# A change to a kernel

A Trainium2 kernel in Tile for eight cores. Each change is traced through the code before it is run; then its result is given, and at the end why.

## The inputs

From the reference program:

~~~python
kernel_name = 'mk_seq_postln_d1_jaxref_r4_756a73'
~~~

The reference program's inputs, by name, type and shape, before any split over the cores:

~~~text
L0_attn_batch: bfloat16 [16, 1024, 256]
L0_attn_W_qkv: bfloat16 [256, 768]
L0_attn_u_qkv: bfloat16 [768]
L0_attn_sigma_qkv: bfloat16 [1]
L0_attn_W_proj: bfloat16 [256, 256]
L0_attn_u_proj: bfloat16 [256]
L0_attn_sigma_proj: bfloat16 [1]
L0_ffn_weight_fp8: bfloat16 [256, 256]
L0_ffn_bias: bfloat16 [256]
L0_ffn_input_scale: bfloat16 [1]
L0_ffn_weight_scale: bfloat16 [1]
~~~

## The kernel

This version passes the check below.

~~~python
import numpy as np
import concourse.bass as bass
from concourse import mybir
from concourse.libnrt import PhysicalAddress, get_dma_mask_from_physical, logical_to_physical_core_id
F32 = mybir.dt.float32
BF16 = mybir.dt.bfloat16
I32 = mybir.dt.int32
ALU = mybir.AluOpType
ACTF = mybir.ActivationFunctionType
P = 128
D = 256
HEADS = 16
SEQ = 1024
NB = 2
NT = SEQ // P
EPS = 1e-5
CHUNKS = [(0, 0, 4), (0, 4, 4), (1, 0, 4), (1, 4, 3), (1, 7, 1)]
BANK = 512
def input_shard_spec():
    return {"L0_attn_batch": (("core_a", "core_b", "hbm"), None, None)}
def super_units(heads, qt0, nqt):
    units = []
    for i in range(0, len(heads), 2):
        pair = heads[i:i + 2]
        stream = []
        for h in pair:
            stream += [(h, kt, qt0 + j) for kt in range(qt0) for j in range(nqt)]
        rows = [[(h, qt0 + j, qt0 + q) for q in range(j, nqt)] for j in range(nqt) for h in pair]
        if nqt == 4:
            rows = rows[0:2] + [rows[2] + rows[6], rows[3] + rows[7], rows[4] + rows[5]]
        elif nqt == 3:
            rows = [rows[0] + rows[4], rows[1] + rows[5], rows[2] + rows[3]]
        for row in rows:
            stream += row
        assert len(stream) % 4 == 0
        for c in range(0, len(stream), 4):
            segs = []
            for h, kt, qt in stream[c:c + 4]:
                if segs and segs[-1][0] == h and segs[-1][1] == kt and segs[-1][2] + segs[-1][3] == qt:
                    segs[-1][3] += 1
                else:
                    segs.append([h, kt, qt, 1])
            units.append(segs)
    return units
def kernel(tc, ins, outs):
    nc = tc.nc
    x = ins["L0_attn_batch"]
    out = outs[0]
    par_np = np.zeros((P, 8), np.float32)
    for p in range(P):
        par_np[p, p // 16] = 1.0
    par_d = nc.inline_tensor(par_np, name="par_c")
    import contextlib
    with contextlib.ExitStack() as st:
        cpool = st.enter_context(tc.tile_pool(name="const", bufs=1))
        work = st.enter_context(tc.tile_pool(name="work", bufs=2))
        ppool = st.enter_context(tc.tile_pool(name="pp", bufs=6))
        spsum = st.enter_context(tc.tile_pool(name="spsum", bufs=1, space=bass.MemoryType.PSUM))
        mpsum = st.enter_context(tc.tile_pool(name="mpsum", bufs=3, space=bass.MemoryType.PSUM))
        xs = cpool.tile([P, NB * NT, D], BF16, name="xs")
        ident = cpool.tile([P, P], BF16, name="ident")
        par = cpool.tile([P, 8], F32, name="par")
        wqkv = cpool.tile([P, 2, 3 * D], BF16, name="wqkv")
        uq = cpool.tile([P, 3 * D], BF16, name="uq")
        wp = cpool.tile([P, 2, D], BF16, name="wp")
        up = cpool.tile([P, D], BF16, name="up")
        wf = cpool.tile([P, 2, D], BF16, name="wf")
        bias = cpool.tile([P, D], BF16, name="bias")
        scal = cpool.tile([P, 4], BF16, name="scal")
        xsrc = x.rearrange("b (t p) d -> p (b t) d", p=P)
        wsrc = ins["L0_attn_W_qkv"].rearrange("(c p) d -> p c d", p=P)
        nc.sync.dma_start(out=xs[:, 0:4, :], in_=xsrc[:, 0:4, :])
        nc.scalar.dma_start(out=uq[:], in_=ins["L0_attn_u_qkv"][:].partition_broadcast(P))
        nc.sync.dma_start(out=wqkv[:, 0, :], in_=wsrc[:, 0, :])
        nc.scalar.dma_start(out=wqkv[:, 1, :], in_=wsrc[:, 1, :])
        nc.sync.dma_start(out=par[:], in_=par_d[:, :])
        nc.sync.dma_start(out=scal[:, 0:1], in_=ins["L0_attn_sigma_qkv"][:].partition_broadcast(P))
        nc.gpsimd.memset(ident[:], 1.0)
        nc.gpsimd.affine_select(out=ident[:], in_=ident[:], pattern=[[1, P]], compare_op=ALU.is_equal, fill=0.0,
                                base=0, channel_multiplier=-1)
        warm = cpool.tile([P, 1], F32, name="warm")
        nc.vector.memset(warm[:], 0.0)
        nc.scalar.activation(warm[:], warm[:], ACTF.Exp)
        ones = cpool.tile([P, P], F32, name="ones")
        nc.vector.memset(ones[:], 1.0)
        nc.sync.dma_start(out=xs[:, 4:8, :], in_=xsrc[:, 4:8, :])
        nc.sync.dma_start(out=wp[:], in_=ins["L0_attn_W_proj"].rearrange("(c p) d -> p c d", p=P))
        nc.sync.dma_start(out=up[:], in_=ins["L0_attn_u_proj"][:].partition_broadcast(P))
        nc.sync.dma_start(out=scal[:, 1:2], in_=ins["L0_attn_sigma_proj"][:].partition_broadcast(P))
        nc.sync.dma_start(out=scal[:, 2:3], in_=ins["L0_ffn_input_scale"][:].partition_broadcast(P))
        nc.sync.dma_start(out=scal[:, 3:4], in_=ins["L0_ffn_weight_scale"][:].partition_broadcast(P))
        nc.sync.dma_start(out=wf[:], in_=ins["L0_ffn_weight_fp8"].rearrange("(c p) d -> p c d", p=P))
        nc.sync.dma_start(out=bias[:], in_=ins["L0_ffn_bias"][:].partition_broadcast(P))
        nc.sync.dma_start(out=xs[:, 8:16, :], in_=xsrc[:, 8:16, :])
        half = cpool.tile([P, 4], F32, name="half")
        nc.gpsimd.memset(half[:], 0.5)
        mhalf = cpool.tile([P, 4], F32, name="mhalf")
        nc.gpsimd.memset(mhalf[:], -0.5)
        xT = cpool.tile([P, 2, NB * SEQ], BF16, name="xT")
        qT = cpool.tile([P, 2, NB * SEQ], BF16, name="qT")
        kT = [cpool.tile([P, 2, NB * SEQ], BF16, name=f"kT{i}") for i in range(8)]
        v17 = cpool.tile([P, NB * NT, HEADS, 17], BF16, name="v17")
        nc.gpsimd.memset(v17[:, :, :, 16:17], 1.0)
        osb = cpool.tile([P, NB * NT, D], BF16, name="osb")
        every = nc.dram_tensor("every", [P, 7, NB * NT, D], BF16)
        def sigma(w, u, ncols, nm, pool, tag, act):
            wu = cpool.tile([P, 2], F32, name=f"wu_{nm}")
            for c in range(2):
                junk = work.tile([P, 3 * D], BF16, tag="junk", name="junk")
                nc.vector.scalar_tensor_tensor(
                    out=junk[:, :ncols], in0=w[:, c, :], scalar=1.0, in1=u[:],
                    op0=ALU.mult, op1=ALU.mult, accum_out=wu[:, c:c + 1])
            wub = cpool.tile([P, 2], BF16, name=f"wub_{nm}")
            nc.vector.tensor_copy(wub[:], wu[:])
            yield 2, 1.0, True
            nch = ncols // P
            ps = pool.tile([P, 512], F32, tag=tag, name="sig_ps")
            for j in range(nch):
                for c in range(2):
                    nc.tensor.matmul(ps[:, j:j + 1], lhsT=w[:, c, j * P:(j + 1) * P], rhs=wub[:, c:c + 1],
                                     start=(c == 0), stop=(c == 1))
            sq = cpool.tile([P, 2], F32, name=f"sq_{nm}")
            rsb = cpool.tile([P, 8], F32, name=f"rsb_{nm}")
            nc.vector.scalar_tensor_tensor(
                out=rsb[:, 6:8], in0=wub[:], scalar=1.0, in1=wub[:],
                op0=ALU.mult, op1=ALU.mult, accum_out=sq[:, 1:2])
            if act:
                nc.scalar.activation(rsb[:, :nch], ps[:, :nch], ACTF.Square, accum_out=sq[:, 0:1])
            else:
                nc.vector.tensor_copy(rsb[:, :nch], ps[:, :nch])
                nc.vector.scalar_tensor_tensor(
                    out=rsb[:, :nch], in0=rsb[:, :nch], scalar=1.0, in1=rsb[:, :nch],
                    op0=ALU.mult, op1=ALU.mult, accum_out=sq[:, 0:1])
            yield 1, 0.3, True
            tot = pool.tile([P, 512], F32, tag=tag, name="sig_tot")
            nc.tensor.matmul(tot[:, 0:2], lhsT=ones[:], rhs=sq[:], start=True, stop=True)
            r = cpool.tile([P, 1], F32, name=f"r_{nm}")
            nc.vector.reciprocal(r[:], tot[:, 0:1])
            ratio = cpool.tile([P, 1], F32, name=f"ratio_{nm}")
            nc.vector.tensor_tensor(ratio[:], tot[:, 1:2], r[:], op=ALU.mult)
            rat[nm] = ratio
            yield 1, 0.3
        rat = {}
        def k_mm(blk, g, pool, tag):
            tok = slice(blk * 512, (blk + 1) * 512)
            kp = pool.tile([P, 512], F32, tag=tag, name="k_ps")
            for h in range(2):
                nc.tensor.matmul(kp[:], lhsT=wqkv[:, h, D + g * P:D + (g + 1) * P], rhs=xT[:, h, tok],
                                 start=(h == 0), stop=(h == 1))
            kf = work.tile([P, 512], BF16, tag="kf", name="kf", bufs=3)
            return kp, kf
        def k_mask(blk, g, kf, which):
            tok = slice(blk * 512, (blk + 1) * 512)
            for a in which:
                nc.vector.tensor_scalar(kT[a][:, g, tok], kf[:], par[:, a:a + 1], None, op0=ALU.mult)
        def q_mm(blk, g, pool, tag):
            tok = slice(blk * 512, (blk + 1) * 512)
            qp = pool.tile([P, 512], F32, tag=tag, name="q_ps")
            for h in range(2):
                nc.tensor.matmul(qp[:], lhsT=wqkv[:, h, g * P:(g + 1) * P], rhs=xT[:, h, tok],
                                 start=(h == 0), stop=(h == 1))
            return qp
        def q_ev(blk, g, qp):
            tok = slice(blk * 512, (blk + 1) * 512)
            nc.vector.tensor_scalar(qT[:, g, tok], qp[:], qsc[:], None, op0=ALU.mult)
        def v_part(blk, tt, pool, tag, act):
            t0 = blk * 4
            vp = pool.tile([P, 2, D], F32, tag=tag, name="v_ps")
            for t in range(2):
                a = (t0 + tt * 2 + t) * P
                for h in range(2):
                    nc.tensor.matmul(vp[:, t, :], lhsT=xT[:, h, a:a + P], rhs=wqkv[:, h, 2 * D:3 * D],
                                     start=(h == 0), stop=(h == 1))
            o, i = (v17[:, t0 + tt * 2:t0 + tt * 2 + 2, :, 0:16], vp[:].rearrange("p t (h e) -> p t h e", h=HEADS))
            if act:
                nc.scalar.activation(o, i, ACTF.Copy)
            else:
                nc.vector.tensor_copy(o, i)
        def kq_gen(blk, g):
            kp, kf = k_mm(blk, g, mpsum, "m")
            nc.vector.tensor_copy(kf[:], kp[:])
            yield 1, 0.65
            for a in range(0, 8, 2):
                k_mask(blk, g, kf, (a, a + 1))
                yield 0, 0.5, a == 6
            q_ev(blk, g, q_mm(blk, g, mpsum, "m"))
            yield 1, 0.65, True
        def qkv_gen(blk):
            t0 = blk * 4
            tok = slice(blk * 512, (blk + 1) * 512)
            tp = mpsum.tile([P, 2, 512], BF16, tag="m", name="xt_ps")
            for h in range(2):
                for t in range(4):
                    nc.tensor.transpose(tp[:, h, t * P:(t + 1) * P], xs[:, t0 + t, h * P:(h + 1) * P], ident[:])
            for h in range(2):
                nc.vector.tensor_copy(xT[:, h, tok], tp[:, h, :])
            yield 2, 1.2, True
            for g in range(2):
                yield from kq_gen(blk, g)
            for tt in range(2):
                v_part(blk, tt, mpsum, "m", False)
                yield 1, 0.6, True
        M_ALL = {mybir.EngineType.PE, mybir.EngineType.Activation, mybir.EngineType.DVE}
        order = st.enter_context(tc.manual_schedule(engines=M_ALL))
        xt_a = spsum.tile([P, 3, 512], F32, tag="s0", name="xt_a")
        xt_b = spsum.tile([P, 2, 512], F32, tag="s1", name="xt_b")
        for h, tpp in enumerate((xt_a, xt_b)):
            tv = tpp[:, 0, :].bitcast(BF16)
            for t in range(4):
                nc.tensor.transpose(tv[:, t * P:(t + 1) * P], xs[:, t, h * P:(h + 1) * P], ident[:])
            if h == 0:
                nc.vector.tensor_copy(xT[:, h, 0:512], tv[:, 0:512])
            else:
                nc.scalar.activation(xT[:, h, 0:512], tv[:, 0:512], ACTF.Copy)
        sg = sigma(wqkv, uq, 3 * D, "qkv", mpsum, "m", True)
        kp0, kf0 = k_mm(0, 0, mpsum, "m")
        nc.scalar.activation(kf0[:], kp0[:], ACTF.Copy)
        next(sg)
        qp0 = xt_a[:, 1, :]
        for h in range(2):
            nc.tensor.matmul(qp0, lhsT=wqkv[:, h, 0:P], rhs=xT[:, h, 0:512], start=(h == 0), stop=(h == 1))
        next(sg)
        v_part(0, 0, mpsum, "m", True)
        v_part(0, 1, mpsum, "m", True)
        k_mask(0, 0, kf0, (0, 1, 2, 3, 4))
        next(sg)
        sig2 = cpool.tile([P, 1], F32, name="sig2")
        qsc = cpool.tile([P, 1], F32, name="qsc")
        nc.gpsimd.tensor_tensor(sig2[:], scal[:, 0:1], scal[:, 0:1], op=ALU.mult)
        nc.vector.scalar_tensor_tensor(out=qsc[:], in0=rat["qkv"][:], scalar=0.25, in1=sig2[:], op0=ALU.mult, op1=ALU.mult)
        nc.vector.tensor_scalar(qT[:, 0, 0:256], qp0[:, 0:256], qsc[:], None, op0=ALU.mult)
        nc.scalar.activation(qT[:, 0, 256:512], qp0[:, 256:512], ACTF.Copy, scale=qsc[:])
        k_mask(0, 0, kf0, (5, 6, 7))
        def rest0():
            yield from kq_gen(0, 1)
        s12 = cpool.tile([P, 1], F32, name="s12")
        sc_f = cpool.tile([P, 4], F32, name="sc_f")
        inv_is = cpool.tile([P, 1], F32, name="inv_is")
        eps2 = cpool.tile([P, 1], F32, name="eps2")
        bias_z = cpool.tile([P, D], F32, name="bias_z")
        wfT = cpool.tile([P, 2, D], BF16, name="wfT")
        fsc = sc_f[:, 3:4]
        def prep():
            yield from sigma(wp, up, D, "proj", mpsum, "m", False)
            nc.vector.tensor_copy(sc_f[:], scal[:])
            r12 = cpool.tile([P, 1], F32, name="r12")
            root = cpool.tile([P, 1], F32, name="root12")
            nc.vector.tensor_tensor(r12[:], rat["qkv"][:], rat["proj"][:], op=ALU.mult)
            nc.gpsimd.tensor_tensor(root[:], r12[:], half[:, 0:1], op=ALU.pow)
            yield 1, 0.2
            nc.vector.scalar_tensor_tensor(out=s12[:], in0=root[:], scalar=sc_f[:, 0:1], in1=sc_f[:, 1:2], op0=ALU.mult, op1=ALU.mult)
            ais = cpool.tile([P, 1], F32, name="ais")
            nc.vector.scalar_tensor_tensor(out=ais[:], in0=sc_f[:, 2:3], scalar=-1.0, in1=sc_f[:, 2:3], op0=ALU.mult, op1=ALU.max)
            nc.vector.reciprocal(inv_is[:], ais[:])
            nc.vector.scalar_tensor_tensor(out=eps2[:], in0=inv_is[:], scalar=EPS, in1=inv_is[:], op0=ALU.mult, op1=ALU.mult)
            nc.vector.tensor_scalar(bias_z[:], bias[:], inv_is[:], None, op0=ALU.mult)
            yield 0, 0.6, True
            wft_ps = mpsum.tile([P, 2, D], BF16, tag="m", name="wft_ps")
            for i in range(2):
                for o in range(2):
                    nc.tensor.transpose(wft_ps[:, i, o * P:(o + 1) * P], wf[:, o, i * P:(i + 1) * P], ident[:])
            nc.vector.tensor_copy(wfT[:], wft_ps[:])
            yield 1, 0.4
        class Chunk:
            pass
        def make_chunk(ci, b, qt0, nqt):
            ch = Chunk()
            ch.ci, ch.b, ch.qt0, ch.nqt = ci, b, qt0, nqt
            ch.attn = work.tile([P, 4, D], BF16, tag="attn", name="attn")
            hgs = [(0, 0), (0, 1), (1, 0), (1, 1)]
            per = max(1, min(4, 512 // (nqt * 4 * 17)))
            ch.supers = [hgs[i:i + per] for i in range(0, 4, per)]
            ch.units = []
            ch.avt = {}
            ch.left = {}
            for si, sup in enumerate(ch.supers):
                heads = [(g, a) for (g, sh) in sup for a in range(4 * sh, 4 * sh + 4)]
                us = super_units(heads, qt0, nqt)
                ch.units += [(si, u) for u in us]
                ch.left[si] = len(us)
            return ch
        class Grp:
            pass
        def emit_qk(G):
            ch = G.ch
            G.s_ps = spsum.tile([P, G.cap, 512], F32, tag="s%d" % (3 - G.cap), name="s_ps")
            for i, (si, segs) in enumerate(G.us):
                c0 = 0
                for ((g, a), kt, qlo, nq) in segs:
                    ktok = ch.b * SEQ + kt * P
                    qtok = ch.b * SEQ + qlo * P
                    nc.tensor.matmul(G.s_ps[:, i, c0:c0 + nq * P], lhsT=kT[a][:, g, ktok:ktok + P],
                                     rhs=qT[:, g, qtok:qtok + nq * P], start=True, stop=True)
                    c0 += nq * P
        def emit_exp(G):
            n = len(G.us)
            p_sb = ppool.tile([P, 3, 512], BF16, tag="p", name="p_sb")
            G.p_sb = p_sb
            nc.scalar.activation(p_sb[:, 0:n, :], G.s_ps[:, 0:n, :], ACTF.Exp)
            pos = []
            for i, (si, segs) in enumerate(G.us):
                c0 = 4 * i
                for (h, kt, qlo, nq) in segs:
                    if kt == qlo:
                        pos.append(c0)
                    c0 += nq
            pv = p_sb[:].rearrange("p c (j w) -> p (c j) w", w=P)
            while pos:
                n = 1
                if len(pos) > 1:
                    d = pos[1] - pos[0]
                    while n < len(pos) and pos[n] - pos[n - 1] == d:
                        n += 1
                v = pv[:, pos[0]:pos[n - 1] + 1:d, :] if n > 1 else pv[:, pos[0]:pos[0] + 1, :]
                nc.gpsimd.affine_select(out=v, in_=v, pattern=[[0, n], [1, P]],
                                        compare_op=ALU.is_ge, fill=0.0, base=0, channel_multiplier=-1)
                pos = pos[n:]
        def emit_av(G):
            ch = G.ch
            nqt, qt0, b = ch.nqt, ch.qt0, ch.b
            attn_v = ch.attn[:].rearrange("p t (g s x e) -> p t g s x e", g=2, s=2, x=4)
            done = 0.0
            for i, (si, segs) in enumerate(G.us):
                first = si not in ch.avt
                if first:
                    ch.avt[si] = mpsum.tile([P, nqt, len(ch.supers[si]), 4, 17], F32, tag="m", name="av_ps")
                av = ch.avt[si]
                ch.left[si] -= 1
                c0 = 0
                for bi, ((g, a), kt, qlo, nq) in enumerate(segs):
                    gi = ch.supers[si].index((g, a // 4))
                    for j in range(nq):
                        last = ch.left[si] == 0 and bi == len(segs) - 1 and j == nq - 1
                        nc.tensor.matmul(
                            av[:, qlo + j - qt0, gi, a % 4, :], lhsT=G.p_sb[:, i, c0:c0 + P],
                            rhs=v17[:, b * NT + kt, 8 * g + a, :],
                            start=first, stop=last, skip_group_check=True)
                        first = False
                        c0 += P
                if ch.left[si] == 0:
                    ng = len(ch.supers[si])
                    rec = work.tile([P, 64], F32, tag="rec", name="rec", bufs=4)
                    rv = rec[:, :nqt * ng * 4].rearrange("p (t g r) -> p t g r", t=nqt, g=ng)
                    for gj, (gg, ss) in enumerate(ch.supers[si]):
                        nc.vector.reciprocal(rv[:, :, gj, :], av[:, :, gj, :, 16])
                        nc.vector.tensor_tensor(
                            attn_v[:, 0:nqt, gg, ss, :, :], av[:, :, gj, :, 0:16],
                            rv[:, :, gj, :].unsqueeze(3).to_broadcast([P, nqt, 4, 16]), op=ALU.mult)
                        done += 0.2 + 0.09 * nqt
            return done
        def post(ci, b, qt0, nqt, attn):
            t0 = b * NT + qt0
            aT_ps = mpsum.tile([P, 2, 512], BF16, tag="m", name="aT_ps")
            for h in range(2):
                for t in range(nqt):
                    nc.tensor.transpose(aT_ps[:, h, t * P:(t + 1) * P], attn[:, t, h * P:(h + 1) * P], ident[:])
            aT = work.tile([P, 2, 512], BF16, tag="aT", name="aT")
            nc.vector.tensor_copy(aT[:, :, :nqt * P], aT_ps[:, :, :nqt * P])
            yield 2, 0.28 * nqt, True
            y = work.tile([P, 4, D], F32, tag="y", name="y")
            mv = work.tile([P, 4, 2], F32, tag="mv", name="mv")
            rstd = work.tile([P, 4], F32, tag="rstd", name="rstd")
            x1 = work.tile([P, 4, D], F32, tag="x1", name="x1")
            def norm_stats(src, eps, extra):
                bss = []
                for t in range(nqt):
                    bs = work.tile([P, 6], F32, tag="bs", name="bs", bufs=6)
                    nc.vector.bn_stats(out=bs[:], in_=src[:, t, :])
                    bss.append(bs)
                    if t < nqt - 1:
                        yield 0, 0.4
                for t in range(nqt):
                    nc.vector.bn_aggr(out=mv[:, t, :], in_=bss[t][:])
                nc.vector.tensor_scalar(rstd[:, :nqt], mv[:, :nqt, 1], eps, None, op0=ALU.add)
                nc.gpsimd.tensor_tensor(rstd[:, :nqt], rstd[:, :nqt], mhalf[:, :nqt], op=ALU.pow)
                yield 2, 0.6
                if extra:
                    nc.vector.tensor_scalar(rstd[:, :nqt], rstd[:, :nqt], inv_is[:], None, op0=ALU.mult)
            for tt in range(0, nqt, 2):
                n = min(2, nqt - tt)
                pj = mpsum.tile([P, 2, D], F32, tag="m", name="pj")
                for t in range(n):
                    for h in range(2):
                        nc.tensor.matmul(pj[:, t, :], lhsT=aT[:, h, (tt + t) * P:(tt + t + 1) * P], rhs=wp[:, h, :],
                                         start=(h == 0), stop=(h == 1))
                nc.vector.scalar_tensor_tensor(
                    out=y[:, tt:tt + n, :], in0=pj[:, :n, :], scalar=s12[:], in1=xs[:, t0 + tt:t0 + tt + n, :],
                    op0=ALU.mult, op1=ALU.add)
                yield 1, 0.33 * n, tt + 2 < nqt
            yield from norm_stats(y, EPS, True)
            xq = work.tile([P, 4, D], BF16, tag="xq", name="xq")
            pairs = [slice(t, min(t + 2, nqt)) for t in range(0, nqt, 2)]
            mags = [work.tile([P, 2, D], F32, tag="mag", name="mag") for _ in pairs]
            rqs = [work.tile([P, 2, D], F32, tag="rq", name="rq") for _ in pairs]
            for t in range(nqt):
                nc.vector.tensor_scalar(x1[:, t, :], y[:, t, :], mv[:, t, 0:1], rstd[:, t:t + 1],
                                        op0=ALU.subtract, op1=ALU.mult)
                if t % 2 == 1:
                    yield 0, 0.5
            for ts, mag in zip(pairs, mags):
                nn = ts.stop - ts.start
                nc.vector.tensor_scalar(mag[:, :nn, :].bitcast(I32), x1[:, ts, :].bitcast(I32), 0x7F800000, 0x00400000,
                                        op0=ALU.bitwise_and, op1=ALU.bitwise_or)
            yield 0, 0.7
            for ts, mag in zip(pairs, mags):
                nn = ts.stop - ts.start
                nc.vector.tensor_scalar(mag[:, :nn, :], mag[:, :nn, :], float(2 ** 20), 1.5 * 2 ** 14,
                                        op0=ALU.mult, op1=ALU.max)
            yield 0, 0.7
            for ts, mag, rq in zip(pairs, mags, rqs):
                nn = ts.stop - ts.start
                nc.vector.tensor_tensor(rq[:, :nn, :], x1[:, ts, :], mag[:, :nn, :], op=ALU.add)
                yield 0, 0.33 * nn
            for i, (ts, mag, rq) in enumerate(zip(pairs, mags, rqs)):
                nn = ts.stop - ts.start
                nc.vector.tensor_tensor(xq[:, ts, :], rq[:, :nn, :], mag[:, :nn, :], op=ALU.subtract)
                yield (2, 0.33 * nn, True) if i == len(pairs) - 1 else (0, 0.33 * nn)
            qT_ps = mpsum.tile([P, 2, 512], BF16, tag="m", name="qT_ps")
            for h in range(2):
                for t in range(nqt):
                    nc.tensor.transpose(qT_ps[:, h, t * P:(t + 1) * P], xq[:, t, h * P:(h + 1) * P], ident[:])
            xqT = work.tile([P, 2, 512], BF16, tag="xqT", name="xqT")
            nc.vector.tensor_scalar(xqT[:, :, :nqt * P], qT_ps[:, :, :nqt * P], 448.0, -448.0, op0=ALU.min, op1=ALU.max)
            for t in range(nqt):
                nc.gpsimd.tensor_tensor(x1[:, t, :], x1[:, t, :], bias_z[:], op=ALU.add)
            yield 2, 0.28 * nqt, True
            for tt in range(0, nqt, 2):
                n = min(2, nqt - tt)
                fp = mpsum.tile([P, 2, D], F32, tag="m", name="fp")
                for t in range(n):
                    for h in range(2):
                        nc.tensor.matmul(fp[:, t, :], lhsT=xqT[:, h, (tt + t) * P:(tt + t + 1) * P], rhs=wfT[:, h, :],
                                         start=(h == 0), stop=(h == 1))
                nc.vector.scalar_tensor_tensor(
                    out=y[:, tt:tt + n, :], in0=fp[:, :n, :], scalar=fsc, in1=x1[:, tt:tt + n, :],
                    op0=ALU.mult, op1=ALU.add)
                yield 1, 0.33 * n, tt + 2 < nqt
            yield from norm_stats(y, eps2[:], False)
            for t in range(nqt):
                nc.vector.tensor_scalar(osb[:, t0 + t, :], y[:, t, :], mv[:, t, 0:1], rstd[:, t:t + 1],
                                        op0=ALU.subtract, op1=ALU.mult)
            exchange(ci, b, qt0, nqt)
        outv = out.rearrange("(r b) (t p) d -> r b p t d", r=8, p=P)
        with tc.collective(replica_groups=[list(range(8))], shared_outs=[every[:]], sems=len(CHUNKS)) as cc:
            def exchange(ci, b, qt0, nqt):
                t0 = b * NT + qt0
                sl = slice(t0, t0 + nqt)
                for arm in tc.SwitchCoreId([mybir.EngineType.Pool, mybir.EngineType.SP], n=128):
                    rank = arm.logical % 8
                    base = arm.logical - rank
                    root = PhysicalAddress.from_phys(logical_to_physical_core_id(base, arm.node_id_4), node_id=arm.node_id_4)
                    if rank:
                        cc.remote_dma(every[:, rank - 1, sl, :], osb[:, sl, :], remote_sem=cc.sems[ci], pid=root.pnc,
                                      routing_id=root.rid, dma_engine_mask=get_dma_mask_from_physical(arm.pa.phys, root.phys))
                    else:
                        cc.wait_entry_barrier(synchronizes=[every[:]])
                        total = sum(bin(get_dma_mask_from_physical(
                            logical_to_physical_core_id(base + r, arm.node_id_4), root.phys)).count("1") for r in range(1, 8))
                        cc.wait_inc(cc.sems[ci], total, acquire=[every[:, :, sl, :]])
                        nc.sync.dma_start(out=outv[0, b, :, qt0:qt0 + nqt, :], in_=osb[:, sl, :])
                        for r in range(1, 8):
                            nc.sync.dma_start(out=outv[r, b, :, qt0:qt0 + nqt, :], in_=every[:, r - 1, sl, :])
            chunks = {}
            fill = []
            names = {}
            now = [0]
            def add(name, gen, pe=True):
                ent = [gen, now[0], name, pe]
                fill.append(ent)
                names[name] = ent
            budget = [0.0]
            pes = [0]
            def step(ent):
                try:
                    y_ = next(ent[0])
                    ent[1] = now[0] + y_[0]
                    ent[3] = len(y_) > 2 and y_[2]
                    budget[0] -= y_[1]
                    return True
                except StopIteration:
                    fill.remove(ent)
                    names.pop(ent[2], None)
                    return False
            def run_fill(width):
                budget[0] = min(budget[0] + width * 0.00075, 1.3)
                pes[0] = 1
                while budget[0] > 0:
                    for ent in list(fill):
                        if ent[1] <= now[0] and (pes[0] or not ent[3]):
                            pes[0] -= 1 if ent[3] else 0
                            step(ent)
                            break
                    else:
                        return
            def drain(name):
                while name in names:
                    step(names[name])
            seq = []
            for ci, (b, qt0, nqt) in enumerate(CHUNKS):
                chunks[ci] = ch = make_chunk(ci, b, qt0, nqt)
                for u in ch.units:
                    if seq and seq[-1].ch is ch and len(seq[-1].us) < seq[-1].cap:
                        seq[-1].us.append(u)
                    else:
                        G = Grp()
                        G.ch, G.us, G.cap = ch, [u], 2 if len(seq) % 2 else 3
                        seq.append(G)
            need = {1: "qkv1", 2: "qkv2", 3: "qkv3"}
            def qk(i):
                if i >= len(seq):
                    return
                G = seq[i]
                if G is not seq[0] and G.ch is not seq[i - 1].ch and G.ch.ci in need:
                    drain(need[G.ch.ci])
                if G.ch.ci == 0 and any(u[0] > 1 for u in G.us):
                    drain("rest0")
                emit_qk(G)
            add("rest0", rest0())
            add("qkv1", qkv_gen(1))
            add("prep", prep(), False)
            add("qkv2", qkv_gen(2))
            add("qkv3", qkv_gen(3))
            LAG = 2
            av_done = [0]
            def av_step(j):
                budget[0] -= emit_av(seq[j])
                pch = seq[j].ch
                if j + 1 < len(seq) and seq[j + 1].ch is not pch:
                    add(f"post{pch.ci}", post(pch.ci, pch.b, pch.qt0, pch.nqt, pch.attn))
                    fill.insert(sum(e[2].startswith("post") for e in fill[:-1]), fill.pop())
            qk(0)
            qk(1)
            for i, G in enumerate(seq):
                now[0] = i
                emit_exp(G)
                if i == 0:
                    run_fill(1536)
                qk(i + 2)
                if i % 2 and i > LAG:
                    av_step(i - LAG - 1)
                    av_step(i - LAG)
                    av_done[0] = i - LAG + 1
                run_fill(len(G.us) * 512)
            for j in range(av_done[0], len(seq)):
                av_step(j)
            while fill:
                step(fill[0])
            ch = seq[-1].ch
            for _ in post(ch.ci, ch.b, ch.qt0, ch.nqt, ch.attn):
                pass
~~~

## The check

Each version is built for the chip and then run in the instruction-level simulator with its race detector on. The run must end, and the outputs must be finite and agree with the reference within bounds. A version can fail by a data race, a semaphore race, a deadlock, NaN or inf, wrong values, a read of memory that it has not written, or a refusal by the build. The simulator fills memory that was never written with NaN and refuses most reads of bytes that still belong to an earlier tile. Tile gives a tile its slot at its first write; tiles of one tag take their slots in the order in which the code first writes them, while other ready work may be reordered; a deadlock over slots is found when the kernel is built.

## Change 1, to the kernel above

~~~diff
--- before.py
+++ after.py
@@ -14,24 +14,21 @@
 NB = 2
 NT = SEQ // P
 EPS = 1e-5
-CHUNKS = [(0, 0, 4), (0, 4, 4), (1, 0, 4), (1, 4, 3), (1, 7, 1)]
+CHUNKS = [(0, 0, 4), (0, 4, 4), (1, 0, 4), (1, 4, 2), (1, 6, 1), (1, 7, 1)]
+CAPS = (2, 2, 1)
 BANK = 512
 def input_shard_spec():
     return {"L0_attn_batch": (("core_a", "core_b", "hbm"), None, None)}
 def super_units(heads, qt0, nqt):
     units = []
-    for i in range(0, len(heads), 2):
-        pair = heads[i:i + 2]
-        stream = []
-        for h in pair:
-            stream += [(h, kt, qt0 + j) for kt in range(qt0) for j in range(nqt)]
-        rows = [[(h, qt0 + j, qt0 + q) for q in range(j, nqt)] for j in range(nqt) for h in pair]
+    m = 2 if nqt == 4 else 4
+    for i in range(0, len(heads), m):
+        some = heads[i:i + m]
+        full = [(h, kt, qt0 + j) for h in some for kt in range(qt0) for j in range(nqt)]
+        rows = [[(h, qt0 + j, qt0 + q) for q in range(j, nqt)] for j in range(nqt) for h in some]
         if nqt == 4:
             rows = rows[0:2] + [rows[2] + rows[6], rows[3] + rows[7], rows[4] + rows[5]]
-        elif nqt == 3:
-            rows = [rows[0] + rows[4], rows[1] + rows[5], rows[2] + rows[3]]
-        for row in rows:
-            stream += row
+        stream = [blk for row in rows for blk in row] + full
         assert len(stream) % 4 == 0
         for c in range(0, len(stream), 4):
             segs = []
@@ -54,7 +51,7 @@
     with contextlib.ExitStack() as st:
         cpool = st.enter_context(tc.tile_pool(name="const", bufs=1))
         work = st.enter_context(tc.tile_pool(name="work", bufs=2))
-        ppool = st.enter_context(tc.tile_pool(name="pp", bufs=6))
+        ppool = st.enter_context(tc.tile_pool(name="pp", bufs=9))
         spsum = st.enter_context(tc.tile_pool(name="spsum", bufs=1, space=bass.MemoryType.PSUM))
         mpsum = st.enter_context(tc.tile_pool(name="mpsum", bufs=3, space=bass.MemoryType.PSUM))
         xs = cpool.tile([P, NB * NT, D], BF16, name="xs")
@@ -202,7 +199,7 @@
                 yield 1, 0.6, True
         M_ALL = {mybir.EngineType.PE, mybir.EngineType.Activation, mybir.EngineType.DVE}
         order = st.enter_context(tc.manual_schedule(engines=M_ALL))
-        xt_a = spsum.tile([P, 3, 512], F32, tag="s0", name="xt_a")
+        xt_a = spsum.tile([P, 2, 512], F32, tag="s0", name="xt_a")
         xt_b = spsum.tile([P, 2, 512], F32, tag="s1", name="xt_b")
         for h, tpp in enumerate((xt_a, xt_b)):
             tv = tpp[:, 0, :].bitcast(BF16)
@@ -237,6 +234,7 @@
         sc_f = cpool.tile([P, 4], F32, name="sc_f")
         inv_is = cpool.tile([P, 1], F32, name="inv_is")
         eps2 = cpool.tile([P, 1], F32, name="eps2")
+        is2 = cpool.tile([P, 1], F32, name="is2")
         bias_z = cpool.tile([P, D], F32, name="bias_z")
         wfT = cpool.tile([P, 2, D], BF16, name="wfT")
         fsc = sc_f[:, 3:4]
@@ -252,6 +250,7 @@
             ais = cpool.tile([P, 1], F32, name="ais")
             nc.vector.scalar_tensor_tensor(out=ais[:], in0=sc_f[:, 2:3], scalar=-1.0, in1=sc_f[:, 2:3], op0=ALU.mult, op1=ALU.max)
             nc.vector.reciprocal(inv_is[:], ais[:])
+            nc.vector.tensor_tensor(is2[:], ais[:], ais[:], op=ALU.mult)
             nc.vector.scalar_tensor_tensor(out=eps2[:], in0=inv_is[:], scalar=EPS, in1=inv_is[:], op0=ALU.mult, op1=ALU.mult)
             nc.vector.tensor_scalar(bias_z[:], bias[:], inv_is[:], None, op0=ALU.mult)
             yield 0, 0.6, True
@@ -268,7 +267,7 @@
             ch.ci, ch.b, ch.qt0, ch.nqt = ci, b, qt0, nqt
             ch.attn = work.tile([P, 4, D], BF16, tag="attn", name="attn")
             hgs = [(0, 0), (0, 1), (1, 0), (1, 1)]
-            per = max(1, min(4, 512 // (nqt * 4 * 17)))
+            per = {1: 4, 2: 2, 3: 2, 4: 1}[nqt]
             ch.supers = [hgs[i:i + per] for i in range(0, 4, per)]
             ch.units = []
             ch.avt = {}
@@ -283,7 +282,7 @@
             pass
         def emit_qk(G):
             ch = G.ch
-            G.s_ps = spsum.tile([P, G.cap, 512], F32, tag="s%d" % (3 - G.cap), name="s_ps")
+            G.s_ps = spsum.tile([P, G.cap, 512], F32, tag="s%d" % G.slot, name="s_ps")
             for i, (si, segs) in enumerate(G.us):
                 c0 = 0
                 for ((g, a), kt, qlo, nq) in segs:
@@ -294,7 +293,7 @@
                     c0 += nq * P
         def emit_exp(G):
             n = len(G.us)
-            p_sb = ppool.tile([P, 3, 512], BF16, tag="p", name="p_sb")
+            p_sb = ppool.tile([P, 2, 512], BF16, tag="p", name="p_sb")
             G.p_sb = p_sb
             nc.scalar.activation(p_sb[:, 0:n, :], G.s_ps[:, 0:n, :], ACTF.Exp)
             pos = []
@@ -361,7 +360,8 @@
             mv = work.tile([P, 4, 2], F32, tag="mv", name="mv")
             rstd = work.tile([P, 4], F32, tag="rstd", name="rstd")
             x1 = work.tile([P, 4, D], F32, tag="x1", name="x1")
-            def norm_stats(src, eps, extra):
+            x1b = work.tile([P, 4, D], F32, tag="x1b", name="x1b")
+            def norm_stats(src, extra):
                 bss = []
                 for t in range(nqt):
                     bs = work.tile([P, 6], F32, tag="bs", name="bs", bufs=6)
@@ -371,11 +371,12 @@
                         yield 0, 0.4
                 for t in range(nqt):
                     nc.vector.bn_aggr(out=mv[:, t, :], in_=bss[t][:])
-                nc.vector.tensor_scalar(rstd[:, :nqt], mv[:, :nqt, 1], eps, None, op0=ALU.add)
+                if extra:
+                    nc.vector.tensor_scalar(rstd[:, :nqt], mv[:, :nqt, 1], EPS, is2[:], op0=ALU.add, op1=ALU.mult)
+                else:
+                    nc.vector.tensor_scalar(rstd[:, :nqt], mv[:, :nqt, 1], eps2[:], None, op0=ALU.add)
                 nc.gpsimd.tensor_tensor(rstd[:, :nqt], rstd[:, :nqt], mhalf[:, :nqt], op=ALU.pow)
                 yield 2, 0.6
-                if extra:
-                    nc.vector.tensor_scalar(rstd[:, :nqt], rstd[:, :nqt], inv_is[:], None, op0=ALU.mult)
             for tt in range(0, nqt, 2):
                 n = min(2, nqt - tt)
                 pj = mpsum.tile([P, 2, D], F32, tag="m", name="pj")
@@ -387,7 +388,7 @@
                     out=y[:, tt:tt + n, :], in0=pj[:, :n, :], scalar=s12[:], in1=xs[:, t0 + tt:t0 + tt + n, :],
                     op0=ALU.mult, op1=ALU.add)
                 yield 1, 0.33 * n, tt + 2 < nqt
-            yield from norm_stats(y, EPS, True)
+            yield from norm_stats(y, True)
             xq = work.tile([P, 4, D], BF16, tag="xq", name="xq")
             pairs = [slice(t, min(t + 2, nqt)) for t in range(0, nqt, 2)]
             mags = [work.tile([P, 2, D], F32, tag="mag", name="mag") for _ in pairs]
@@ -422,7 +423,7 @@
             xqT = work.tile([P, 2, 512], BF16, tag="xqT", name="xqT")
             nc.vector.tensor_scalar(xqT[:, :, :nqt * P], qT_ps[:, :, :nqt * P], 448.0, -448.0, op0=ALU.min, op1=ALU.max)
             for t in range(nqt):
-                nc.gpsimd.tensor_tensor(x1[:, t, :], x1[:, t, :], bias_z[:], op=ALU.add)
+                nc.gpsimd.tensor_tensor(x1b[:, t, :], x1[:, t, :], bias_z[:], op=ALU.add)
             yield 2, 0.28 * nqt, True
             for tt in range(0, nqt, 2):
                 n = min(2, nqt - tt)
@@ -432,10 +433,10 @@
                         nc.tensor.matmul(fp[:, t, :], lhsT=xqT[:, h, (tt + t) * P:(tt + t + 1) * P], rhs=wfT[:, h, :],
                                          start=(h == 0), stop=(h == 1))
                 nc.vector.scalar_tensor_tensor(
-                    out=y[:, tt:tt + n, :], in0=fp[:, :n, :], scalar=fsc, in1=x1[:, tt:tt + n, :],
+                    out=y[:, tt:tt + n, :], in0=fp[:, :n, :], scalar=fsc, in1=x1b[:, tt:tt + n, :],
                     op0=ALU.mult, op1=ALU.add)
                 yield 1, 0.33 * n, tt + 2 < nqt
-            yield from norm_stats(y, eps2[:], False)
+            yield from norm_stats(y, False)
             for t in range(nqt):
                 nc.vector.tensor_scalar(osb[:, t0 + t, :], y[:, t, :], mv[:, t, 0:1], rstd[:, t:t + 1],
                                         op0=ALU.subtract, op1=ALU.mult)
@@ -458,8 +459,9 @@
                             logical_to_physical_core_id(base + r, arm.node_id_4), root.phys)).count("1") for r in range(1, 8))
                         cc.wait_inc(cc.sems[ci], total, acquire=[every[:, :, sl, :]])
                         nc.sync.dma_start(out=outv[0, b, :, qt0:qt0 + nqt, :], in_=osb[:, sl, :])
-                        for r in range(1, 8):
-                            nc.sync.dma_start(out=outv[r, b, :, qt0:qt0 + nqt, :], in_=every[:, r - 1, sl, :])
+                        for t in range(nqt):
+                            nc.sync.dma_start(out=outv[1:8, b, :, qt0 + t, :],
+                                              in_=every[:, :, t0 + t, :].rearrange("p r d -> r p d"))
             chunks = {}
             fill = []
             names = {}
@@ -473,7 +475,7 @@
             def step(ent):
                 try:
                     y_ = next(ent[0])
-                    ent[1] = now[0] + y_[0]
+                    ent[1] = now[0] + 2.5 * y_[0]
                     ent[3] = len(y_) > 2 and y_[2]
                     budget[0] -= y_[1]
                     return True
@@ -482,11 +484,11 @@
                     names.pop(ent[2], None)
                     return False
             def run_fill(width):
-                budget[0] = min(budget[0] + width * 0.00075, 1.3)
-                pes[0] = 1
+                budget[0] = min(budget[0] + width * 0.00075, 1.0)
+                pes[0] = min(pes[0] + width / 1280, 1)
                 while budget[0] > 0:
                     for ent in list(fill):
-                        if ent[1] <= now[0] and (pes[0] or not ent[3]):
+                        if ent[1] <= now[0] and (pes[0] >= 1 or not ent[3]):
                             pes[0] -= 1 if ent[3] else 0
                             step(ent)
                             break
@@ -503,7 +505,8 @@
                         seq[-1].us.append(u)
                     else:
                         G = Grp()
-                        G.ch, G.us, G.cap = ch, [u], 2 if len(seq) % 2 else 3
+                        G.ch, G.us, G.slot = ch, [u], len(seq) % len(CAPS)
+                        G.cap = CAPS[G.slot]
                         seq.append(G)
             need = {1: "qkv1", 2: "qkv2", 3: "qkv3"}
             def qk(i):
@@ -520,31 +523,27 @@
             add("prep", prep(), False)
             add("qkv2", qkv_gen(2))
             add("qkv3", qkv_gen(3))
-            LAG = 2
-            av_done = [0]
+            AHEAD, LAG = 3, 2
             def av_step(j):
                 budget[0] -= emit_av(seq[j])
                 pch = seq[j].ch
                 if j + 1 < len(seq) and seq[j + 1].ch is not pch:
+                    drain("prep")
                     add(f"post{pch.ci}", post(pch.ci, pch.b, pch.qt0, pch.nqt, pch.attn))
                     fill.insert(sum(e[2].startswith("post") for e in fill[:-1]), fill.pop())
-            qk(0)
-            qk(1)
+            for i in range(AHEAD):
+                qk(i)
             for i, G in enumerate(seq):
-                now[0] = i
+                now[0] += len(G.us)
                 emit_exp(G)
-                if i == 0:
-                    run_fill(1536)
-                qk(i + 2)
-                if i % 2 and i > LAG:
-                    av_step(i - LAG - 1)
+                qk(i + AHEAD)
+                if i >= LAG:
                     av_step(i - LAG)
-                    av_done[0] = i - LAG + 1
                 run_fill(len(G.us) * 512)
-            for j in range(av_done[0], len(seq)):
+            for j in range(len(seq) - LAG, len(seq)):
                 av_step(j)
+            ch = seq[-1].ch
+            add("last", post(ch.ci, ch.b, ch.qt0, ch.nqt, ch.attn))
             while fill:
-                step(fill[0])
-            ch = seq[-1].ch
-            for _ in post(ch.ci, ch.b, ch.qt0, ch.nqt, ch.attn):
-                pass
+                for ent in list(fill):
+                    step(ent)
~~~

### Trace

1. The hunks in order.
 - `CHUNKS` becomes six entries, the last three with nqt 2, 1, 1. `sems=len(CHUNKS)` becomes 6. `CAPS = (2, 2, 1)` is new.
 - `super_units`: four heads per stream when nqt is not 4; diagonal rows come first, full blocks after.
 - `ppool` bufs 6 to 9; `p_sb` width 3 to 2.
 - `xt_a` goes from 3 banks to 2.
 - `is2` is new, written in `prep`, read in `norm_stats`.
 - `per` comes from a table.
 - Tag `s%d` is taken from `G.slot`.
 - `x1b` is a new work tag; `norm_stats` folds the scale in before the pow.
 - `exchange`: one DMA per t covers seven ranks.
 - `step`, `run_fill`, the main loop and the tail: new delays, PE tokens, `AHEAD, LAG = 3, 2`, a drain of `prep`, and a round-robin finish.

2. Units. nqt 4: rows hold 4,4,3,3,2,2,1,1 blocks; the merges give 4,4,4,4,4, so 20, plus 2·qt0·4 full blocks. Chunk 1 has 52 blocks per pair, 13 units. nqt 2, qt0 4, four heads: 8+4+32 = 44, 11 units. nqt 1: 4+24 = 28 and 4+28 = 32, so 7 and 8 units per four heads. All divide by 4, so the assert holds. Totals per chunk: 40, 104, 40, 44, 28, 32 units.

3. Does moving the diagonal first break the PV accumulation? `start=first` is set only on a super's first matmul; the Trainium skill (PSUM page) says such a matmul clears the written bits of the whole bank on its quadrants, after which clear columns are overwritten and set ones added. Each super has its own bank: nqt·per·68 = 272 columns for nqt 4, 2 and 1, under 512. `rec` uses 16 of 64 columns. The order of terms does not matter.

4. PSUM banks: s0 2, s1 2, s2 1, `mpsum` 3, total 8. `xt_a[:, 1, :]` is still inside two banks. Every unit is 512 columns, so `G.s_ps[:, 0:n, :]` is fully written before `emit_exp`, and n ≤ cap ≤ 2 fits `p_sb`.

5. Slots for s tags. Can `qk(i + AHEAD)` wait on a later read? Slot is index mod 3, so group i+3 takes the slot of group i, and `emit_exp(G)` of i is written just before. `xt_a` is last read by the two `qT` writes, before `qk(0)`. `p_sb` lives from i to the AV step at i+2; nine buffers suffice. No cycle here.

6. Masks. `pos` uses 4·i plus block offset; `pv` has 8 blocks. For nqt 1 the first unit gives 0,1,2,3, d = 1, n = 4. Every diagonal block has kt == qlo at its segment's start, since a segment of one row starts at its own j. Full blocks have kt < qt0 and are never masked. Closed.

7. Data before use. Chunk 3 starts at block 3 and `need` drains `qkv3`; chunks 4 and 5 use the same block. With per = 1, chunk 0 supers 2 and 3 are g = 1, and `u[0] > 1` drains `rest0`. The first three groups are 5 units of super 0, covered by the initial masks, `qT` and `v_part` calls.

8. `is2`: `nc.vector.tensor_tensor(is2[:], ais[:], ais[:], op=ALU.mult)` precedes every reader, because `drain("prep")` stands before `add(f"post...`. Value: ((var+EPS)·is²)^-0.5 = rstd/|is|, the same as the old multiply by `inv_is`. The operand is a [P,1] F32 pointer scalar beside an immediate; the Trainium skill on VectorE scalar operands allows both kinds. The second norm still adds `eps2`.

9. `x1b`: GpSimd writes slices 0..nqt-1 from SBUF operands; the FFN add reads slices tt..tt+n-1 below nqt. Every byte read is written first. Space: about 118 KB of constants, 56 KB of work, and 9·2·1024 = 18432 bytes of pp, unchanged. That is near 192 KB, against roughly 208 KiB usable, far from the limit.

10. Exchange DMA. `outv[1:8, b, :, qt0 + t, :]` is [7,128,256]; `every[:, :, t0 + t, :]` rearranged is [7,128,256]. Rank r maps to slot r-1, as before. The wait acquires `every[:, :, sl, :]`, which contains each t. Both sides are DRAM, runs are 512 bytes, and 896 descriptors are far below 65,535. Each ci owns one semaphore.

11. Slot deadlock over `work` tags is the main suspicion, since PE, ACT and DVE keep code order. `attn` has 2 slots: chunk ci+2 first writes at its first finished super, which is safe if `post` ci has emitted its transposes by then. The tightest is post1 against chunk 3, whose first super ends 22 units in, over 60 units after post1 is added. Chunks 4 and 5 write only at their ends. Closed.

12. `bs` has 6 slots. If one nqt-4 post holds 3 and another starts 4, the seventh never frees. post1 and post2 are only about 40 units apart. By hand, with 0.384 budget per unit, cap 1.0, a token per 2.5 units and delays 2.5 or 5: post1 runs aT at 0, pj at 5 and 8, bn at 12, aggr at 13, x1 at 18, the mag steps from 20 to 30, qT at 35, fp at 40 and 43, second bn at 47 and 48, end at 53. post2 is added near 40, needs a token, and reaches bn no sooner than 10 units after its transposes, so past 50. Earlier posts have priority in `fill`, so a budget deficit holds post2 back too. The two bn phases do not mix.

13. post2 against post3: post2's second bn falls near 97, close to post3's first. post3 has nqt 2 and holds 1 `bs` across a yield; 1+4 = 5 fits. `mag` and `rq` have 2 slots; the chain from mag to xq yields delay 0 without a PE flag until its end, so an earlier post is not overtaken inside it.

14. Three posts alive at once would overrun `y` and `x1`. post2 ends near 103, and post4 is added near 112. post3 ends near 130, and `last` is added after 144. The round robin then holds post4 and `last`: two `y`, two `mag`, two `bs`. This fits. The figures are estimates, with margins near ten units.

15. `kf` has 3 slots. A ready earlier generator has priority for its masks, and the token limits new k matmuls, so a fourth live tile does not arise. `mpsum`: each fill step writes and evacuates its tiles within itself; one AV tile stays open. Three slots suffice.

16. Tail: the loop does AV up to len-3, and the tail does the last two. `last` is added once, and `step` removes finished entries from `fill` while the loop goes over a copied list, safely.

17. Weighing: no certain fault appears. The riskiest spot is slot order among overlapping posts, closed by fill priority and the counts in steps 12 to 14; the riskiest new access is `is2`, closed by `drain("prep")`. The forecast is a pass, with some doubt over the timing estimates.

Verdict before the run: it passes the check (chance of passing: 82 in 100).

### Result

The version passed the check.

## Why change 1 passed

A near version read memory that it had not written, or went out of bounds:

~~~text
concourse.bass_interp.WorkerFailure: Worker process crashed during simulation: 1 (exit code 1), 2 (exit code 1), 3 (exit code 1), 4 (exit code 1), 5 (exit code 1), 6 (exit code 1), 7 (exit code 1), 8 (exit code 1)
Worker 1 raised RuntimeError: Attempt to read data for sbuf tensor s12_235 (id: 43) accessed memory that's uninitialized
(The other workers' errors are in this exception's `raised`, and on stderr.)
~~~

From that version to this one:

~~~diff
--- before.py
+++ after.py
@@ -529,4 +529,5 @@
                 pch = seq[j].ch
                 if j + 1 < len(seq) and seq[j + 1].ch is not pch:
+                    drain("prep")
                     add(f"post{pch.ci}", post(pch.ci, pch.b, pch.qt0, pch.nqt, pch.attn))
                     fill.insert(sum(e[2].startswith("post") for e in fill[:-1]), fill.pop())
~~~

The place most easily broken is the order between `prep` and the first post. `post` reads `s12` in its projection step and `is2`, `inv_is`-derived `eps2`, `bias_z`, `wfT` and `fsc` later, and all of these are written only as the generator `prep` is stepped. New posts are moved ahead of it: `fill.insert(sum(e[2].startswith("post") for e in fill[:-1]), fill.pop())` gives them priority over `prep`, `qkv2` and `qkv3`. The change also paces filling differently: delays become `2.5 * y_[0]` while `now[0]` counts units instead of groups, the budget cap falls to 1.0, and PE tokens accrue by `width / 1280`.

The rule comes from the code and the message: a reader emitted before the writer reads unwritten bytes where no dependency makes it wait for the later write, and here none does. `drain("prep")` in `av_step` steps `prep` to its end before `add(f"post{pch.ci}", ...)`, so every reader follows every writer in emission order.

The near version differs only in that line, and its simulator stopped on `s12_235` as uninitialized. The message does not name the reader, but the only read of `s12` in the code is `scalar=s12[:]` in `post`. In the earlier kernel no drain stood there either; since it passed, its pacing let `prep` write each of these buffers but `is2`, which is new, before a post read it.

On a chip. No chip run of this version is shown, and a pass in the simulator leaves that open.

The trace in hindsight. The forecast was right. Step 8 decided it: it named `drain("prep")` before `add(f"post...` as the line ordering `is2`, though it did not extend this to `s12`, the tensor of the message.

Step 11's "over 60 units after post1 is added" holds: both ends are AV steps with the same lag, and 40 + 22 = 62 units lie between them. Its "The tightest is post1 against chunk 3" is false: chunk 5 first writes `attn` 28 + 32 = 60 units after post3 is added, which is two fewer. Step 7's "chunks 4 and 5 use the same block" holds: block 3 is the 128-token tiles 4 to 7 of batch 1.



Steps 12 to 15 rested on estimated pacing; the pass settles that no slot deadlock arose in this build.

To carry over. When a change slows or reorders generator-driven filler work, check for each buffer a later generator reads that its writer's generator is forced to finish first, rather than only being likely to.
